# A change to a kernel

A Trainium2 kernel in raw Bass. Each change is traced through the code before it is run; then its result is given, and at the end why.

## The inputs

From the reference program:

~~~python
kernel_name = 'mk_metaformer_d2_conv_nchw128_r2_4f5443'
~~~

The reference program's inputs, by name, type and shape:

~~~text
x: float32 [16, 64, 36, 100]
L0_conv_w_d: float32 [64, 64, 1, 9]
L0_conv_w_u: float32 [64, 64, 1, 9]
L0_conv_w_r: float32 [64, 64, 9, 1]
L0_conv_w_l: float32 [64, 64, 9, 1]
L0_ffn_gate_w: float32 [32, 64]
L0_ffn_gate_b: float32 [32]
L0_ffn_weight1: float32 [32, 65, 256]
L0_ffn_weight2: float32 [32, 257, 64]
L1_conv_w_d: float32 [64, 64, 1, 9]
L1_conv_w_u: float32 [64, 64, 1, 9]
L1_conv_w_r: float32 [64, 64, 9, 1]
L1_conv_w_l: float32 [64, 64, 9, 1]
L1_ffn_W: float32 [64, 64]
L1_ffn_V: float32 [64, 64]
L1_ffn_gamma: float32 [64]
L1_ffn_beta: float32 [64]
~~~

## The kernel

This version passes the check below. Parts that the changes do not touch are left out, as marked.

~~~python
import concourse.bass as bass
from concourse import mybir
from contextlib import ExitStack
B, C, H, W = 16, 64, 36, 100
HB = B // 2
S = H * W
HP, WP = H // 2, W // 2
SLOT = S // 2
HALF = (HB + 1) * SLOT
KT = 9
OFFS = (0, -2, -1, 1, 2)
NO = len(OFFS)
# ... lines 13 to 19 stand in the diff
TC = 120
NTC = S // TC
EDGE = 1
SPLIT_TAPS = 2 * 2 * NO * 128
SPLIT_LINES = 4 * HB * (WP + 2 * EDGE)
# ... lines 25 to 31 left out
def metaformer(nc, x, conv_w, gate_w, gate_b, weight1, weight2, rnn_w, rnn_v, gamma, beta, out, t_dram, x1_dram, x2_dram):
# ... lines 33 to 35 left out
    ds = bass.ds
    with ExitStack() as ctx:
        def sb(name, shape):
            return ctx.enter_context(nc.sbuf_tensor(name, shape, fp32))
        def sem(name):
            return ctx.enter_context(nc.semaphore(name))
        img = sb("img", [128, 2 * HALF])
# ... lines 43 to 56 stand in the diff
        pooled = pooled_bns[0:D1, :]
        bns = pooled_bns[:, 0:NG * 2 * NCH * 6]
        ident = sb("ident", [128, 128])
        centre = sb("centre", [128, 128])
        average = sq[:, 0:128]
        gate_lhg = sb("gate_lhg", [128, 2 * 128])
        gate = gate_lhg[:, :]
# ... lines 64 to 70 stand in the diff
        wbd = sb("wbd", [128, 128])
        gb = sb("gb", [64, 2])
        bnm = sb("bnm", [128, 16])
        fold = sb("fold", [128, 128])
        warm = sb("warm", [1, 1])
        idle = ctx.enter_context(nc.sbuf_tensor("idle", [128, 512], mybir.dt.bfloat16))
        eps = sb("eps", [128, 5])
        ones = sb("ones", [1, B])
        PS = [ctx.enter_context(nc.psum_tensor(f"ps{i}", [128, 512], fp32)) for i in range(8)]
        def half(buf, h):
            return buf[h * 64:(h + 1) * 64]
# ... lines 82 to 90 left out
        stage = [xl[:, 5952 + j * SEG * HB:5952 + (j + 1) * SEG * HB].rearrange("p (t b) -> p t b", b=HB) for j in range(2)]
        swap = [xl[0:64, LEFT + h * HB * WP:LEFT + (h + 1) * HB * WP].rearrange("p (b j) -> p b j", b=HB) for h in range(2)]
        column = [xl[:, LEFT + (2 * WP + h * HP) * HB:LEFT + (2 * WP + (h + 1) * HP) * HB].rearrange("p (b j) -> p b j", b=HB) for h in range(2)]
        taps_part = [split[:, p * 2 * NO * 128:(p + 1) * 2 * NO * 128] for p in range(2)]
        def split_line(h, part):
            n = HB * (WP + 2 * EDGE)
            a = SPLIT_TAPS + (2 * h + part) * n
            return split[:, a:a + n].rearrange("p (b j) -> p b j", b=HB)
# ... lines 99 to 105 stand in the diff
            b, a = (3, e - 28) if e < 31 else (5, 0)
            return slots[0:D1, 1, b, 16 * C + a * HID:16 * C + (a + 1) * HID]
        def w2_at(c, e):
            return slots[:, 1, 1 + 2 * (2 * c + e // 16), (e % 16) * C:(e % 16 + 1) * C]
# ... lines 110 to 115 left out
        setup_dma, consts, gate_t, gate_ready = sem("setup_dma"), sem("consts"), sem("gate_t"), sem("gate_ready")
        centre_ready, pick_ready, spread_ready = sem("centre_ready"), sem("pick_ready"), sem("spread_ready")
        wdma, wtr, wcp, taps_ready = ([sem(f"{n}{l}") for l in range(2)] for n in ("wdma", "wtr", "wcp", "taps_ready"))
        class Norm:
            def __init__(self, n):
                self.loaded = [sem(f"ln{n}_loaded{r}") for r in range(RING)]
                if n > 0:
                    self.stored = [sem(f"ln{n}_stored{r}") for r in range(RING)]
                    self.summed = sem(f"ln{n}_summed")
                    self.mixed = sem(f"ln{n}_mixed")
                if n in (1, 3):
                    self.copied = sem(f"ln{n}_copied")
                    self.taken = sem(f"ln{n}_taken")
                self.centred = sem(f"ln{n}_centred")
                self.squared = sem(f"ln{n}_squared")
                self.var = sem(f"ln{n}_var")
# ... lines 132 to 139 stand in the diff
        state = [[sem(f"state{l}_{h}") for h in range(2)] for l in range(2)]
        hi = [[sem(f"hi{l}_{h}") for h in range(2)] for l in range(2)]
        lo = [[sem(f"lo{l}_{h}") for h in range(2)] for l in range(2)]
        taps_hi, taps_lo = ([sem(f"{n}{l}") for l in range(2)] for n in ("taps_hi", "taps_lo"))
        conv = [[sem(f"conv{l}_{h}") for h in range(2)] for l in range(2)]
        relaid = [[sem(f"relaid{l}_{h}") for h in range(2)] for l in range(2)]
        put_back = [[sem(f"put_back{l}_{h}") for h in range(2)] for l in range(2)]
        top_max, top_found, exp_done, replaced, inverse, kept_top, prob_ready = (
            sem(n) for n in ("top_max", "top_found", "exp_done", "replaced", "inverse", "kept_top", "prob_ready"))
        prob_saved = sem("prob_saved")
# ... lines 150 to 157 stand in the diff
        pool_done = sem("pool_done")
        passed = sem("passed")
        step_mm, step_y, seg_done, x2_in, added, out_st = (
            sem(n) for n in ("step_mm", "step_y", "seg_done", "x2_in", "added", "out_st"))
        staged, filled = sem("staged"), sem("filled")
        SPREAD = (PS[4], PS[7])
# ... lines 164 to 178 left out
        SIDE = (LOW, HIGH)
        FIRST_SLOT = (0, 1)
# ... lines 181 to 199 left out
        SRC = [nat(x), nat(x), nat(t_dram), nat(x1_dram)]
        DST = [None, nat(t_dram), nat(x1_dram), nat(x2_dram)]
        EPS = [EPS_C, EPS_T, EPS_C, EPS_T]
        N2 = 2 * NCH
        def index(u, k):
            g, d, v = u
            return g * N2 + (d * N2 + v * NCH + k)
# ... lines 207 to 239 left out
        def stat_rows(v, k):
            return 2 * v + k % 2, 2 * (k // 2)
        def token_pieces(k):
            a, b = k * CH, (k + 1) * CH
            if b <= SLOT:
                return [(0, 0, a, CH)]
            if a >= SLOT:
                return [(0, 1, a - SLOT, CH)]
            return [(0, 0, a, SLOT - a), (SLOT - a, 1, 0, b - SLOT)]
        def slot_tokens(z, b, a, m):
            return slots[:, z, ds(b, 1), a:a + m].rearrange("p b t -> p (b t)")
        def whole(b):
            return slots[:, :, ds(b, 1), :].rearrange("p z b t -> p z (b t)")
# ... lines 253 to 258 stand in the diff
        def sp_norm(sp, i, meanwhile=None):
            st = ln[i]
            def turn(g, final=False):
                at = [batch(i, (g, v // 2, v % 2)) for v in range(2 if final else 3)]
                if not final:
                    at = [sp.snap(b) for b in at]
                def chunk(t, n, h):
                    v, k = n // NCH, n % NCH
                    return t[h, :, ds(at[v], 1), k * CH:(k + 1) * CH].rearrange("c b t -> c (b t)")
                for n in range(N2):
                    r = n % RING
                    if DST[i] is None:
                        sp.wait_ge(st.centred, g * N2 + (n + 1))
                        own(sp)
                    else:
                        sp.wait_ge(st.summed, g * N2 + (n + 1))
                        for h in range(2):
                            sp.dma_start(chunk(DST[i], n, h), half(sums, h)[:, r * CH:(r + 1) * CH]).then_inc(st.stored[r], 16)
                    if not final or n + RING < N2:
                        for h in range(2):
                            sp.dma_start(half(ring, h)[:, r * CH:(r + 1) * CH], chunk(SRC[i], n + RING, h)
                                         ).then_inc(st.loaded[r], 16)
            for r in range(RING):
                for h in range(2):
                    sp.dma_start(half(ring, h)[:, r * CH:(r + 1) * CH],
                                 SRC[i][h, :, batch(i, (0, 0, 0)), r * CH:(r + 1) * CH]).then_inc(st.loaded[r], 16)
            with sp.Fori(0, NG - 1) as g:
                turn(g)
            turn(NG - 1, final=True)
            if meanwhile:
                meanwhile()
# ... lines 290 to 295 stand in the diff
                         weight1[e0:e0 + n].rearrange("e d h -> d e h")).then_inc(ew_dma, 16)
        def load_b2(sp, e0, n):
            sp.dma_start(b2_at(e0, n).rearrange("p (e o) -> p e o", e=n),
                         weight2[e0:e0 + n, HID:D2, :].rearrange("e p o -> p e o")).then_inc(ew_dma, 16)
        def load_w2(sp, part):
            c, e0 = part // 2, 16 * (part % 2)
            sp.dma_start(slots[:, 1, 1 + 2 * part, 0:16 * C].rearrange("p (e o) -> p e o", e=16),
                         weight2[e0:e0 + 16, c * 128:(c + 1) * 128, :].rearrange("e p o -> p e o")).then_inc(ew_dma, 16)
        def early_weights(sp):
            sp.wait_ge(ln[1].copied, NG * N2)
# ... lines 306 to 312 left out
            sp.wait_ge(prob_ready, 2 * NG)
# ... lines 314 to 321 left out
        def _(sp):
            sp.dma_start(graw[:, :], gate_w).then_inc(setup_dma, 16)
            for q in range(4):
                sp.dma_start(gbias[q * E:(q + 1) * E, :], gate_b.rearrange("(e a) -> e a", a=1)).then_inc(setup_dma, 16)
            sp_taps(sp, 0)
            sp.dma_start(wraw_r[:, 0:64], rnn_w).then_inc(rdma, 16)
# ... lines 328 to 338 stand in the diff
                sp.dma_start(x2b, nat_all(x2_dram)[:, :, ds(i * (BODY * SEG), BODY * SEG)]).then_inc(x2_in, 16)
                sp.wait_ge(added, i * BODY + (BODY + 2))
                sp.dma_start(nat_all(out.rearrange("b c h w -> b c (h w)"))[:, :, ds(i * (BODY * SEG), BODY * SEG)],
                             ob).then_inc(out_st, 16)
            sp.wait_ge(out_st, 16 * (NIT + 1))
        def stage_segment(pool, j, z, t):
            own(pool)
            pool.tensor_copy(stage[j].rearrange("p t b -> p b t"), slots[:, z, 0:HB, ds(t, SEG)]).then_inc(staged, 1)
        @block.gpsimd
        def _(pool):
# ... lines 349 to 365 left out
            alone(pool.memset(pick[:, :], 0.0))
            for h in range(2):
                alone(pool.memset(half(pick, h)[:, 126 + h:127 + h], 1.0 / C))
            ones_at = sums[:, 0:5 * 128]
            alone(pool.memset(ones_at, 0.0))
            pool.sem_inc(pick_ready, 1)
            for v in range(2):
                for k in range(NCH):
                    for h in range(2):
                        q, p = stat_rows(v, k)
# ... lines 376 to 394 stand in the diff
            with pool.Fori(0, SLOT_SEGS // 2 - 1) as q:
                for j in range(2):
                    pool.wait_ge(filled, q * 2 + (j + 1))
                    stage_segment(pool, j, 0, q * (2 * SEG) + (j + 2) * SEG)
            with pool.Fori(0, SLOT_SEGS // 2) as q:
# ... lines 400 to 414 left out
        def pe_norm(pe, i, before=None, after=None, ending=None):
            st = ln[i]
            source = sums if DST[i] is not None else ring
            def phase(units):
                for n in range(NCH):
                    u, k, prev = behind(n, 0, units)
                    if u:
                        r = k % RING
                        if before:
                            for m in ((0, 1) if k == 0 else (k + 1,)):
                                if m < NCH:
                                    before(u, m)
                        if i == 0:
                            pe.wait_ge(st.loaded[r], (ring_use(u, k) + 1) * LANDED)
                        else:
                            pe.wait_ge(st.summed, index(u, k + 1))
                        if k >= RING or prev:
                            pe.wait_ge(st.kept, index(u, k - RING + 1))
                        pe.matmul(PS[r][:, 0:CH], centre[:, :], source[:, r * CH:(r + 1) * CH], start=True, stop=True
                                  ).then_inc(st.centred, 1)
                    u, k, prev = behind(n, SCALE, units)
                    if u:
                        q, p = stat_rows(u[2], k)
                        if i == 0 and k == 0 and not (prev or units[0][1]):
                            pe.wait_ge(spread_ready, 1)
                        if k == 0:
                            pe.wait_ge(st.rstd, units_before(u) * PIECES + PIECES)
                        if k >= 2 or prev:
                            pe.wait_ge(st.normed, index(u, k - 1))
                        for part in range(2):
                            last = pe.matmul(SPREAD[(u[2] * NCH + k) % 2][:, 0:CH], spread[32 * q:32 * q + 32, p * 64:p * 64 + 128],
                                             rparts[32 * q:32 * q + 32, part * CH:(part + 1) * CH],
                                             start=(part == 0), stop=(part == 1))
                        last.then_inc(st.spread, 1)
                    u, k, prev = behind(n, 2, units)
                    if u:
                        q, p = stat_rows(u[2], k)
                        c0 = 126 - 32 * (q % 2) - p
                        j = (u[2] * NCH + k) % 2
                        pe.wait_ge(st.squared, index(u, k + 1))
                        pe.matmul(PS[3][u[2] * 64:(u[2] + 1) * 64, 0:CH], pick[:, c0:c0 + 64], sq[:, j * CH:(j + 1) * CH],
                                  start=(k == 0), stop=(k == NCH - 1)).then_inc(st.var, 1)
                    u, k, prev = behind(n, SCALE + 2, units)
# ... lines 458 to 463 stand in the diff
                    acc = banks[h][:, 0:HB * WP].rearrange("p (b j) -> p b j", b=HB)
                    def products(tap_part, line_part):
                        for d in OFFS:
                            t0 = (k * NO + d + 2) * 128
                            j0, j1 = (0, WP) if abs(d) < 2 else (max(0, -d), min(WP, WP - d))
# ... lines 469 to 496 left out
        def logits(pe, u, k, prev):
# ... lines 498 to 500 left out
            if k >= 2:
                pe.wait_ge(ln[1].taken, g * NCH + (k - 1))
            pe.wait_ge(ln[1].normed, index(u, k + 1))
# ... lines 504 to 506 left out
            last.then_inc(ln[1].mixed, 1)
        def pooling(pe, g):
            for c in range(NTC + 2):
# ... lines 510 to 512 left out
                if c < NTC:
                    bank = PS[5 + c % RING]
                    if c >= RING:
                        pe.wait_ge(tt_ready[(c - RING) % 2], g * (NTC // 2) + ((c - RING) // 2 + 1))
# ... lines 517 to 521 left out
                if c >= 2:
                    m = c - 2
                    pe.wait_ge(tt_ready[m % 2], g * (NTC // 2) + (m // 2 + 1))
                    o = (m % RING) * 384
                    for v in range(2):
                        last = pe.matmul(PS[0][v * 64:(v + 1) * 64, 0:128], tt[:, o + v * 64:o + (v + 1) * 64],
                                         tt[:, o + 128 + v * 128:o + 256 + v * 128], start=(m == 0), stop=(m == NTC - 1))
                    last.then_inc(pool_mm, 1)
            pe.wait_ge(pool_kept, g + 1)
# ... lines 531 to 547 stand in the diff
                pe.wait_ge(ln[3].taken, index(u, k - 1))
            pe.wait_ge(ln[3].normed, index(u, k + 1))
            for o, z, a, m in token_pieces(k):
                last = pe.matmul(PS[5 + n % 2][:, o:o + m], wbd[:, :], slot_tokens(z, batch(3, u), a, m), start=True, stop=True)
            last.then_inc(ln[3].mixed, 1)
# ... lines 553 to 562 left out
        def _(pe):
            pe.wait_ge(consts, 1)
            pe.wait_ge(setup_dma, 80)
            pe.transpose(PS[7][0:C, 0:E], graw[:, :], ident[0:E, 0:E]).then_inc(gate_t, 1)
            pe.wait_ge(rdma, 64)
            pe.wait_ge(gate_ready, 1)
            for a in range(2):
                last = pe.transpose(PS[7][0:64, 64 + a * 64:128 + a * 64], wraw_r[:, a * 64:(a + 1) * 64], ident[0:64, 0:64])
            last.then_inc(rnn_t, 1)
            pe_taps(pe, 0)
# ... lines 573 to 579 stand in the diff
            pe.wait_ge(ew_dma, 16 * 14)
            pv = pooled[:, :].rearrange("p (b e) -> p e b", e=E)
            for e in range(E):
                for c in range(2):
                    last = pe.matmul(PS[e // 16][:, (e % 16) * 32 + c * 16:(e % 16) * 32 + (c + 1) * 16],
                                     w1_at(e)[:, c * 128:(c + 1) * 128], pv[:, e, :], start=True, stop=True)
                if e % 16 == 15:
                    last.then_inc(hid_mm, 1)
            pe_taps(pe, 1)
            eo = PS[2][0:64, :].rearrange("p (b e) -> p e b", e=E)
            for e in range(E):
                if e % 16 == 0:
                    pe.wait_ge(hid_act, e // 16 + 1)
# ... lines 593 to 595 left out
                last = pe.matmul(eo[:, e, :], b2_at(e), ones[:, 0:B], start=False, stop=True)
            last.then_inc(eo_mm, 1)
            pe.wait_ge(outt_ready, 1)
            for g in range(NG):
# ... lines 600 to 606 stand in the diff
            pe.wait_ge(bn_dve, 1)
            pe.matmul(PS[7][:, 0:1], fold[:, :], bnm[:, 0:1], start=True, stop=True).then_inc(bn_pe, 1)
            pe.wait_ge(bn_dve, 2)
            pe.matmul(PS[7][:, 2:3], fold[:, :], bnm[:, 3:4], start=True, stop=True).then_inc(bn_pe, 1)
# ... lines 611 to 650 left out
        def act_relayout(act, l):
            SWAPS = 3
            def pair_part(h, side, m, row):
                rows = img[SIDE[side][0]:SIDE[side][1], h * HALF:(h + 1) * HALF].rearrange("p (b m x) -> p b m x", m=HP, x=W)
                s0 = FIRST_SLOT[l]
# ... lines 656 to 699 left out
        def column_at(l, h, x):
            s0 = FIRST_SLOT[l]
            return cols_view(ALL, h)[:, s0:s0 + HB, :, ds(x, 1)].rearrange("p b j x -> p b (j x)")
        def act_norm(act, i, copy=False, ending=None):
            st = ln[i]
            def natural(u, k):
                r = k % RING
                if k >= RING or u[1] or u[2]:
                    act.wait_ge(st.stored[r], ring_use(u, k) * LANDED)
                    own(act)
                slot = batch(i, u) + FIRST_SLOT[i // 2]
                for h in range(2):
                    for hp in range(2):
                        rows = half(sums, h)[:, r * CH:(r + 1) * CH].rearrange("p (r j v) -> p r v j", j=WP, v=2)
                        src = cols_view(SIDE[hp], h)[:, ds(slot, 1), k * (CH_ROWS // 2):(k + 1) * (CH_ROWS // 2), :]
                        last = act.activation(rows[:, hp::2, :, :], src.rearrange("p b j (v x) -> p (b j) v x", v=2), ACT.Copy)
                last.then_inc(st.copied, 1)
            def phase(units):
                for n in range(NCH):
                    u, k, prev = behind(n, 0, units)
                    if u and copy:
                        natural(u, k)
                    u, k, prev = behind(n, 1, units)
                    if u:
                        j = (u[2] * NCH + k) % 2
                        act.wait_ge(st.centred, index(u, k + 1))
                        if k >= 2 or prev:
                            act.wait_ge(st.var, index(u, k - 1))
                        act.activation(sq[:, j * CH:(j + 1) * CH], PS[k % RING][:, 0:CH], ACT.Square).then_inc(st.squared, 1)
                        act.activation(xl[:, u[2] * S + k * CH:u[2] * S + (k + 1) * CH], PS[k % RING][:, 0:CH], ACT.Copy
                                       ).then_inc(st.kept, 1)
# ... lines 731 to 739 stand in the diff
                last = act.activation(spare[:, z, a:a + m], PS[5 + k % 2][:, o:o + m], ACT.Identity, bias=gbias[:, 0:1])
            last.then_inc(ln[1].taken, 1)
        def route(act, g):
            for k in range(NCH):
# ... lines 744 to 747 left out
            act.activation(whole(2 * g), spare, ACT.Exp, bias=stat[:, 0:1], accum_out=stat[:, 1:2]).then_inc(exp_done, 1)
# ... lines 749 to 752 left out
            act.activation(tt_pool, PS[0][:, 0:128], ACT.Copy).then_inc(pool_kept, 1)
# ... lines 754 to 759 left out
            act.wait_ge(prob_saved, g + 1)
            own(act)
        def sums_stored(eng, g):
            for r in range(RING):
                eng.wait_ge(ln[1].stored[r], g * (LANDED * N2 // RING) + LANDED * N2 // RING)
            own(eng)
        def take_transposed(eng, g, c, move):
            eng.wait_ge(transposed, g * NTC + (c + 1))
            if c >= RING:
                eng.wait_ge(pool_mm, g * NTC + (c - RING + 1))
            move(tt[:, (c % RING) * 384:(c % RING + 1) * 384], PS[5 + c % RING][0:TC, 0:384]).then_inc(tt_ready[c % 2], 1)
        @block.scalar
        def _(act):
# ... lines 773 to 779 stand in the diff
            for j in range(2):
# ... lines 781 to 791 stand in the diff
            act.wait_ge(rnn_ready, 1)
            act.activation(warm[:, :], ones[0:1, 0:1], ACT.Sigmoid)
            with act.Fori(0, NIT) as i:
# ... lines 795 to 819 left out
        def dve_norm(dve, i, later=None, ending=None):
            st = ln[i]
            def total(u, k):
                r = k % RING
                dve.wait_ge(st.loaded[r], (ring_use(u, k) + 1) * LANDED)
                if i == 2:
                    if k >= RING or u[1] or u[2]:
                        dve.wait_ge(st.stored[r], ring_use(u, k) * LANDED)
                    dve.wait_ge(st.mixed, index(u, k + 1))
                    add = PS[5 + (u[2] * NCH + k) % 2][:, 0:CH]
                else:
                    dve.wait_ge(st.copied, index(u, k + 1))
                    add = sums[:, r * CH:(r + 1) * CH]
                dve.tensor_tensor(sums[:, r * CH:(r + 1) * CH], add, ring[:, r * CH:(r + 1) * CH], ALU.add).then_inc(st.summed, 1)
            def scale(u, k, at):
                c0 = u[2] * S + k * CH
                xc, rs = xl[:, c0:c0 + CH], SPREAD[(u[2] * NCH + k) % 2][:, 0:CH]
                dve.wait_ge(st.spread, index(u, k + 1))
                if i in (0, 2):
                    for h in range(2):
                        for wp in range(2):
                            dst = rows_view(SIDE[wp], h)[:, ds(at, 1), k * CH_ROWS:(k + 1) * CH_ROWS, :]
                            parity = (lambda t: half(t, h).rearrange("p (r j e) -> p r j e", j=WP, e=2)[:, :, :, wp])
                            last = dve.tensor_tensor(dst.rearrange("p b r j -> p (b r) j"), parity(xc), parity(rs), ALU.mult)
                elif i == 1:
                    last = dve.tensor_tensor(xc, xc, rs, ALU.mult)
                else:
                    for o, z, a, c in token_pieces(k):
                        last = dve.tensor_tensor(slot_tokens(z, batch(i, u), a, c), xc[:, o:o + c], rs[:, o:o + c], ALU.mult)
                last.then_inc(st.normed, 1)
            def phase(units):
# ... lines 851 to 855 left out
                for n in range(NCH):
# ... lines 857 to 861 left out
                    if v:
                        w0, w1 = CH * piece // PIECES, CH * (piece + 1) // PIECES
                        done = units_before(v) * PIECES + (piece + 1)
                        r0, high, low = half(rstd, v[2])[:, w0:w1], half(rparts, v[2])[:, w0:w1], half(rparts, v[2])[:, CH + w0:CH + w1]
                        dve.wait_ge(st.std, units_before(v) + 1)
                        dve.reciprocal(r0, r0).then_inc(st.inverse, 1)
# ... lines 868 to 873 left out
                    if v:
                        dve.wait_ge(st.inverse, done)
                        own(dve)
                        dve.tensor_copy(high, r0).then_inc(st.high, 1)
                    u, k, _ = behind(n, SCALE + 3, units)
                    if u and later:
                        later(u, k)
                    if v:
                        dve.wait_ge(st.high, done)
# ... lines 883 to 888 stand in the diff
            dve.max(top8[:, :], spare).then_inc(top_max, 1)
            dve.wait_ge(top_max, g + 1)
            dve.tensor_scalar(stat[:, 0:1], top8[:, 0:1], -1.0, None, ALU.mult).then_inc(top_found, 1)
            other = slots[:, :, 1, :]
            dve.match_replace(other, top8[:, :], spare, GONE).then_inc(replaced, 1)
            dve.wait_ge(exp_done, g + 1)
            own(dve)
            dve.reciprocal(stat[:, 2:3], stat[:, 1:2]).then_inc(inverse, 1)
            dve.wait_ge(replaced, g + 1)
            own(dve)
            def keep_top(z):
                dve.scalar_tensor_tensor(out=spare[:, z], in0=other[:, z], scalar=GONE / 2, in1=whole(2 * g)[:, z],
                                         op0=ALU.is_lt, op1=ALU.mult).then_inc(kept_top, 1)
            def scale(z):
                dve.wait_ge(kept_top, g * 2 + (z + 1))
                if z == 0:
                    dve.wait_ge(inverse, g + 1)
                own(dve)
                dve.tensor_scalar(spare[:, z], spare[:, z], stat[:, 2:3], None, ALU.mult).then_inc(prob_ready, 1)
# ... lines 908 to 921 left out
        def row_at(l, h, r):
            s0 = FIRST_SLOT[l]
# ... lines 924 to 970 left out
        def bn_take(dve, u, k):
            g, d, v = u
            dve.wait_ge(ln[3].mixed, index(u, k + 1))
# ... lines 974 to 976 left out
        def _(dve):
            dve.wait_ge(consts, 1)
            dve.tensor_tensor(centre[:, :], ident[:, :], average[:, :], ALU.subtract).then_inc(centre_ready, 1)
            dve.wait_ge(gate_t, 1)
            for v in range(2):
                for h in range(2):
                    c0 = v * 128 + v * 64 + h * E
                    last = dve.tensor_copy(half(gate, h)[:, c0:c0 + E], PS[7][0:C, 0:E])
            last.then_inc(gate_ready, 1)
            dve.wait_ge(rnn_t, 1)
            for h in range(2):
# ... lines 988 to 1008 stand in the diff
                ins.then_inc(bn_step, 1)
                dve.wait_ge(bn_step, n)
            dve.wait_ge(ln[3].taken, NG * N2)
# ... lines 1012 to 1014 left out
            dve.scalar_tensor_tensor(out=bnm[:, 3:4], in0=bnm[:, 2:3], scalar=bnm[:, 2:3], in1=bnm[:, 1:2],
                                     op0=ALU.mult, op1=ALU.add).then_inc(bn_dve, 1)
# ... lines 1017 to 1021 left out
            dve.tensor_scalar(wrow, wraw_r[:, 0:64], bnm[0:64, 6:7], None, ALU.mult).then_inc(bn_dve, 1)
# ... lines 1023 to 1032 left out
            with dve.Fori(0, NIT) as i:
                dve.wait_ge(x2_in, i * 16 + 16)
                dve.wait_ge(out_st, i * 16 + 16)
                for s in range(BODY):
                    dve.wait_ge(seg_done, i * BODY + (s + 2))
                    dve.tensor_tensor(ob[:, :, s * SEG:(s + 1) * SEG], x2b[:, :, s * SEG:(s + 1) * SEG], yb[0:64, s % 2, :, :],
                                      ALU.add).then_inc(added, 1)
# ... lines 1040 to 1062 left out
~~~

## The check

Each version is built for the chip and then run in the instruction-level simulator with its race detector on. The run must end, and the outputs must be finite and agree with the reference within bounds. A version can fail by a data race, a semaphore race, a deadlock, NaN or inf, wrong values, a read of memory that it has not written, or a refusal by the build. The simulator fills memory that was never written with NaN and refuses most reads of bytes that still belong to an earlier tile.

## Change 1, to the kernel above

~~~diff
--- before.py
+++ after.py
@@ -13,7 +13,9 @@
 CH_ROWS = 4
 CH = CH_ROWS * W
 NCH = H // CH_ROWS
+UNIT = 2 * CH
 RING = 3
+SQUARES = 8
 LANDED = 2 * 16
 E, D1, HID, D2, TOPK = 32, C + 1, 256, 257, 8
 NG = 4
@@ -43,14 +45,16 @@
         with nc.sbuf_tensor("split", [128, SPLIT_TAPS + SPLIT_LINES], fp32r) as split:
             pass
         xl = sb("xl", [128, 2 * S])
-        ring = sb("ring", [128, RING * CH])
+        ring = sb("ring", [128, RING * UNIT])
         sq = sb("sq", [128, 2 * CH])
-        sums = sb("sums", [128, RING * CH])
+        sums = sb("sums", [128, RING * UNIT])
         rparts = ctx.enter_context(nc.sbuf_tensor("rparts", [128, 2 * CH], fp32r))
-        rstd = sb("rstd", [128, CH])
+        rstd = sb("rstd", [128, 2 * CH])
         pick = sb("pick", [128, 254])
         spread = ctx.enter_context(nc.sbuf_tensor("spread", [128, 5 * 128], fp32r))
         taps = sb("taps", [128, 4 * NO * 128])
+        spread32 = sb("spread32", [128, 5 * 128])
+        squares = [xl[:, j * CH:(j + 1) * CH] for j in range(SQUARES)]
         tt = sums[0:TC, 0:RING * 384]
         tt_pool = sq[:, 0:128]
         pooled_bns = sb("pooled_bns", [128, B * E])
@@ -64,7 +68,7 @@
         gbias = sb("gbias", [128, 1])
         top8 = sb("top8", [128, TOPK])
         stat = sb("stat", [128, 8])
-        lhg = gate_lhg[:, :]
+        lhw = gate_lhg[:, :]
         graw = sb("graw", [E, C])
         vt = sb("vt", [65, 64])
         wraw_r = sb("wraw_r", [64, 128])
@@ -99,7 +103,6 @@
         def line_pairs(h, part, a=0, b=WP):
             return split_line(h, part)[:, :, EDGE + a:EDGE + b]
         slots = img[:, :].rearrange("p (z b t) -> p z b t", z=2, b=HB + 1)
-        lh = slots[:, 0, 1, 0:2 * NG * 128]
         def w1_at(e):
             if e < 28:
                 return slots[0:D1, 0, 1 + 2 * (e // 7), (e % 7) * HID:(e % 7 + 1) * HID]
@@ -132,8 +135,9 @@
                 self.kept = sem(f"ln{n}_kept")
                 self.std = sem(f"ln{n}_std")
                 self.inverse = sem(f"ln{n}_inverse")
-                self.high = sem(f"ln{n}_high")
-                self.rstd = sem(f"ln{n}_rstd")
+                if n in (1, 3):
+                    self.high = sem(f"ln{n}_high")
+                    self.rstd = sem(f"ln{n}_rstd")
                 self.spread = sem(f"ln{n}_spread")
                 self.normed = sem(f"ln{n}_normed")
         ln = [Norm(i) for i in range(4)]
@@ -150,8 +154,8 @@
         transposed, pool_mm, pool_kept, pool_tr, pool_read = (
             sem(n) for n in ("transposed", "pool_mm", "pool_kept", "pool_tr", "pool_read"))
         tt_ready = [sem(f"tt_ready{j}") for j in range(2)]
-        ew_dma, hid_mm, hid_act, eo_mm, outt_ready, lh_zero, lh_tr, lh_ready, lhg_ready = (
-            sem(n) for n in ("ew_dma", "hid_mm", "hid_act", "eo_mm", "outt_ready", "lh_zero", "lh_tr", "lh_ready", "lhg_ready"))
+        ew_dma, hid_mm, hid_act, eo_mm, outt_ready, lh_tr, lh_ready = (
+            sem(n) for n in ("ew_dma", "hid_mm", "hid_act", "eo_mm", "outt_ready", "lh_tr", "lh_ready"))
         rdma, rnn_t, rnn_w_ready, bn_pe, bn_dve, bn_step, rnn_ready = (
             sem(n) for n in ("rdma", "rnn_t", "rnn_w_ready", "bn_pe", "bn_dve", "bn_step", "rnn_ready"))
         bn_std = sem("bn_std")
@@ -253,6 +257,24 @@
         spare = slots[:, :, HB, :]
         def own(eng):
             eng.sem_inc(passed, 1)
+        UNITS = NG * NCH
+        LAG = NCH + 3
+        XC = {0: (0, 1, 2, 4), 2: (0, 1, 2)}
+        VAR, MIX, SPREAD32 = 3, (4, 5), (6, 7)
+        def group_of(i, n):
+            g, k = n // NCH, n % NCH
+            return (g if i == 0 else NG - 1 - g), k
+        def unit_of(buf, r):
+            return buf[:, r * UNIT:(r + 1) * UNIT]
+        def parity_of(t, wp):
+            return t.rearrange("p (r j e) -> p r j e", j=WP, e=2)[:, :, :, wp]
+        def rows_of(i, n, h):
+            g, k = group_of(i, n)
+            s0 = FIRST_SLOT[i // 2] + 2 * g
+            rows = img[:, h * HALF:(h + 1) * HALF].rearrange("p (b x) -> p b x", b=HB + 1)
+            return rows[:, s0:s0 + 2, k * CH // 2:(k + 1) * CH // 2]
+        def pair(t):
+            return t.rearrange("p (v x) -> p v x", v=2)
         NIT = S // (BODY * SEG)
         SLOT_SEGS = SLOT // SEG
         block = ctx.enter_context(nc.Block())
@@ -290,6 +312,28 @@
             if DST[i] is not None:
                 for r in range(RING):
                     sp.wait_ge(st.stored[r], LANDED * NG * (N2 // RING))
+        def sp_row_norm(sp, i):
+            st = ln[i]
+            def tokens(t, n, h):
+                g, k = group_of(i, n)
+                return t[h, :, 2 * g:2 * g + 2, k * CH:(k + 1) * CH]
+            def load(n):
+                for h in range(2):
+                    sp.dma_start(pair(half(unit_of(ring, n % RING), h)), tokens(SRC[i], n, h)).then_inc(st.loaded[n % RING], 16)
+            for n in range(RING):
+                load(n)
+            for n in range(UNITS):
+                if DST[i] is None:
+                    sp.wait_ge(st.centred, 2 * n + 2)
+                else:
+                    sp.wait_ge(st.summed, 2 * n + 2)
+                    for h in range(2):
+                        sp.dma_start(tokens(DST[i], n, h), pair(half(unit_of(sums, n % RING), h))).then_inc(st.stored[n % RING], 16)
+                if n + RING < UNITS:
+                    load(n + RING)
+            if DST[i] is not None:
+                for r in range(RING):
+                    sp.wait_ge(st.stored[r], LANDED * UNITS // RING)
         def load_w1(sp, e0, n):
             slot = slots[0:D1, 0, 1 + 2 * (e0 // 7), 0:n * HID] if e0 < 28 else slots[0:D1, 1, 3 if n > 1 else 5, 16 * C:16 * C + n * HID]
             sp.dma_start(slot.rearrange("p (e h) -> p e h", e=n),
@@ -328,11 +372,11 @@
             sp.dma_start(wraw_r[:, 64:128], rnn_v).then_inc(rdma, 16)
             sp.dma_start(gb[:, 0:1], gamma.rearrange("(e a) -> e a", a=1)).then_inc(rdma, 16)
             sp.dma_start(gb[:, 1:2], beta.rearrange("(e a) -> e a", a=1)).then_inc(rdma, 16)
-            sp_norm(sp, 0)
+            sp_row_norm(sp, 0)
             sp_norm(sp, 1, meanwhile=lambda: early_weights(sp))
             sp.wait_ge(pool_read, NG)
             sp_taps(sp, 1)
-            sp_norm(sp, 2)
+            sp_row_norm(sp, 2)
             sp_norm(sp, 3)
             sp.wait_ge(rnn_ready, 1)
             with sp.Fori(0, NIT) as i:
@@ -376,19 +420,12 @@
                         part = ones_at[:, p * 64 + h * 64:p * 64 + (h + 1) * 64]
                         alone(pool.affine_select(out=part, in_=part, compare_op=ALU.not_equal, fill=1.0, base=-(32 * q + p + h),
                                                  pattern=[[0, 64]], channel_multiplier=1))
-            pool.tensor_copy(spread[:, :], ones_at).then_inc(spread_ready, 1)
+            pool.tensor_copy(spread[:, :], ones_at)
+            pool.tensor_copy(spread32[:, :], ones_at).then_inc(spread_ready, 1)
             with pool.Fori(0, NG) as g:
                 pool.wait_ge(prob_ready, g * 2 + 2)
                 own(pool)
                 pool.tensor_copy(whole(2 * g), spare).then_inc(prob_saved, 1)
-            pool.wait_ge(eo_mm, 1)
-            pool.memset(lh, 0.0).then_inc(lh_zero, 1)
-            pool.wait_ge(lh_ready, 1)
-            pool.tensor_copy(lhg[:, :], lh[:, (NG - 1) * 256:NG * 256]).then_inc(lhg_ready, 1)
-            with pool.Fori(0, NG - 1) as g:
-                pool.wait_ge(ln[2].summed, g * N2 + N2)
-                own(pool)
-                pool.tensor_copy(lhg[:, :], lh[:, ds(g * -256 + (NG - 2) * 256, 256)]).then_inc(lhg_ready, 1)
             pool.wait_ge(rnn_ready, 1)
             for j in range(2):
                 stage_segment(pool, j, 0, j * SEG)
@@ -458,6 +495,71 @@
                     if u and after:
                         after(u, k, prev)
             pipeline(pe, i, phase, ending)
+        def pe_row_norm(pe, i):
+            st = ln[i]
+            def mix(n):
+                g, k = group_of(i, n)
+                for v in range(2):
+                    if n:
+                        pe.wait_ge(st.summed, 2 * n + v - 1)
+                    for h in range(2):
+                        q = 2 * v + h
+                        for o, z, a, m in token_pieces(k):
+                            last = pe.matmul(PS[MIX[v]][h * 64:(h + 1) * 64, o:o + m], lhw[32 * q:32 * q + 32, g * 64:(g + 1) * 64],
+                                             slots[32 * q:32 * q + 32, z, 2 * g, a:a + m], start=True, stop=True)
+                    last.then_inc(st.mixed, 1)
+            def spread_out(n):
+                g, k = n // NCH, n % NCH
+                p = 2 * (k // 2)
+                if k == 0:
+                    pe.wait_ge(st.inverse, g + 1)
+                for h in range(2):
+                    q = 2 * (k % 2) + h
+                    if n:
+                        pe.wait_ge(st.normed, 2 * n + h - 1)
+                    pe.matmul(PS[SPREAD32[h]][:, 0:CH], spread32[32 * q:32 * q + 32, p * 64:p * 64 + 128],
+                              rstd[32 * q:32 * q + 32, (g % 2) * CH:(g % 2 + 1) * CH], start=True, stop=True).then_inc(st.spread, 1)
+            def take_mean(n):
+                if DST[i] is None:
+                    pe.wait_ge(st.loaded[n % RING], (n // RING + 1) * LANDED)
+                else:
+                    pe.wait_ge(st.summed, 2 * n + 2)
+                source = unit_of(ring if DST[i] is None else sums, n % RING)
+                for h in range(2):
+                    j = 2 * n + h
+                    if j >= len(XC[i]):
+                        pe.wait_ge(st.kept, j - len(XC[i]) + 1)
+                    for wp in range(2):
+                        last = pe.matmul(PS[XC[i][j % len(XC[i])]][wp * 64:(wp + 1) * 64, 0:CH].rearrange("p (r j) -> p r j", j=WP),
+                                         half(centre, h)[:, h * 64:(h + 1) * 64], parity_of(half(source, h), wp), start=True, stop=True)
+                    last.then_inc(st.centred, 1)
+            def variances(n):
+                g, k = n // NCH, n % NCH
+                if k % 2 == 0 and k < NCH - 1:
+                    return
+                pe.wait_ge(st.squared, 2 * n + 2)
+                if k == 1 and g:
+                    pe.wait_ge(st.std, g)
+                for m in ((n - 1, n) if k % 2 else (n,)):
+                    km = m % NCH
+                    c0 = 126 - 2 * (km // 2)
+                    for h in range(2):
+                        q = 2 * (km % 2) + h
+                        pe.matmul(PS[VAR][32 * q:32 * q + 32, 0:CH], pick[:, c0:c0 + 32], squares[(2 * m + h) % SQUARES],
+                                  start=(km < 2), stop=(km >= NCH - 2)).then_inc(st.var, 1)
+            if i == 2:
+                pe.wait_ge(lh_ready, 1)
+                pe.wait_ge(prob_saved, NG)
+                mix(0)
+            for n in range(UNITS + LAG):
+                if n >= LAG:
+                    spread_out(n - LAG)
+                if i == 2 and n + 1 < UNITS:
+                    mix(n + 1)
+                if n < UNITS:
+                    take_mean(n)
+                if 0 < n <= UNITS:
+                    variances(n - 1)
         def pe_rows(pe, l, k):
             def step(s, banks):
                 for h in range(2):
@@ -531,17 +633,6 @@
             own(pe)
             pe.transpose(PS[1][:, 0:128], tt_pool, ident[:, :]).then_inc(pool_tr, 1)
             pe.wait_ge(pool_read, g + 1)
-        def mixture(pe, u, k):
-            g, d, v = u
-            n = v * NCH + k
-            if n == 0:
-                pe.wait_ge(lhg_ready, g + (d + 1))
-            if n >= 2:
-                pe.wait_ge(ln[2].summed, index(u, k - 1))
-            for o, z, a, m in token_pieces(k):
-                last = pe.matmul(PS[5 + n % 2][:, o:o + m], lhg[:, (1 - v) * 128:(2 - v) * 128],
-                                 slot_tokens(z, g * -2 + (HB - 2 - 2 * d), a, m), start=True, stop=True)
-            last.then_inc(ln[2].mixed, 1)
         def rnn_input(pe, u, k, prev):
             n = u[2] * NCH + k
             if k >= 2 or prev:
@@ -573,7 +664,8 @@
             pe.wait_ge(wcp[0], 6)
             pe.wait_ge(centre_ready, 1)
             pe.wait_ge(pick_ready, 1)
-            pe_norm(pe, 0)
+            pe.wait_ge(spread_ready, 1)
+            pe_row_norm(pe, 0)
             pe_layer(pe, 0)
             pe.wait_ge(gate_ready, 1)
             pe_norm(pe, 1, after=lambda *at: logits(pe, *at), ending=lambda g: pooling(pe, g))
@@ -600,7 +692,7 @@
                 last = pe.transpose(PS[3][:, g * 64:(g + 1) * 64], outt[:, g * 128:(g + 1) * 128], ident[0:64, 0:64])
             last.then_inc(lh_tr, 1)
             pe.wait_ge(wcp[1], 6)
-            pe_norm(pe, 2, before=lambda u, k: mixture(pe, u, k))
+            pe_row_norm(pe, 2)
             pe_layer(pe, 1)
             pe.wait_ge(rnn_w_ready, 1)
             pe_norm(pe, 3, after=lambda *at: rnn_input(pe, *at))
@@ -731,9 +823,28 @@
                     u, k, prev = behind(n, 3, units)
                     if u and k == NCH - 1:
                         act.wait_ge(st.var, index(u, NCH))
-                        act.activation(half(rstd, u[2]), half(PS[3], u[2])[:, 0:CH], ACT.Sqrt, bias=half(eps, u[2])[:, i:i + 1]
+                        act.activation(half(rstd, u[2])[:, 0:CH], half(PS[3], u[2])[:, 0:CH], ACT.Sqrt, bias=half(eps, u[2])[:, i:i + 1]
                                        ).then_inc(st.std, 1)
             pipeline(act, i, phase, ending)
+        def act_row_norm(act, i):
+            st = ln[i]
+            for n in range(UNITS + 2):
+                if n < UNITS:
+                    for h in range(2):
+                        j = 2 * n + h
+                        xc = PS[XC[i][j % len(XC[i])]][:, 0:CH]
+                        act.wait_ge(st.centred, j + 1)
+                        if j >= SQUARES:
+                            act.wait_ge(st.var, j - SQUARES + 1)
+                        act.activation(squares[j % SQUARES], xc, ACT.Square).then_inc(st.squared, 1)
+                        act.activation(rows_of(i, n, h), pair(xc), ACT.Copy).then_inc(st.kept, 1)
+                m = n - 2
+                if m >= 0 and m % NCH == NCH - 1:
+                    g = m // NCH
+                    act.wait_ge(st.var, 2 * m + 2)
+                    if g >= 2:
+                        act.wait_ge(st.spread, 2 * NCH * (g - 1))
+                    act.activation(rstd[:, (g % 2) * CH:(g % 2 + 1) * CH], PS[VAR][:, 0:CH], ACT.Sqrt, bias=eps[:, i:i + 1]).then_inc(st.std, 1)
         def take_logits(act, g, k):
             act.wait_ge(ln[1].mixed, g * NCH + (k + 1))
             for o, z, a, m in token_pieces(k):
@@ -773,7 +884,7 @@
             act.wait_ge(setup_dma, 80)
             act.wait_ge(consts, 1)
             act.wait_ge(taps_ready[0], 1)
-            act_norm(act, 0)
+            act_row_norm(act, 0)
             split_taps(act, 0)
             act_layer(act, 0)
             act_norm(act, 1, copy=True, ending=lambda g: route(act, g))
@@ -781,11 +892,11 @@
                 act.wait_ge(hid_mm, j + 1)
                 act.activation(hidden[:, j * 512:(j + 1) * 512], PS[j][:, :], ACT.Gelu).then_inc(hid_act, 1)
             act.wait_ge(taps_ready[1], 1)
-            act_norm(act, 2)
+            act_row_norm(act, 2)
             split_taps(act, 1)
             act_layer(act, 1)
             for r in range(RING):
-                act.wait_ge(ln[2].stored[r], LANDED * NG * (N2 // RING))
+                act.wait_ge(ln[2].stored[r], LANDED * UNITS // RING)
             act_norm(act, 3, copy=True)
             act.wait_ge(bn_pe, 2)
             act.activation(bnm[0:64, 4:5], PS[7][0:64, 2:3], ACT.Sqrt, bias=eps[0:64, 4:5]).then_inc(bn_std, 1)
@@ -883,6 +994,35 @@
                         own(dve)
                         dve.tensor_tensor(low, r0, high, ALU.subtract).then_inc(st.rstd, 1)
             pipeline(dve, i, phase, ending)
+        def dve_row_norm(dve, i):
+            st = ln[i]
+            def total(n):
+                r = n % RING
+                dve.wait_ge(st.loaded[r], (n // RING + 1) * LANDED)
+                if n >= RING:
+                    dve.wait_ge(st.stored[r], n // RING * LANDED)
+                    dve.wait_ge(st.centred, 2 * (n - RING) + 2)
+                for v in range(2):
+                    dve.wait_ge(st.mixed, 2 * n + v + 1)
+                    dve.tensor_tensor(unit_of(sums, r)[:, v * CH:(v + 1) * CH], PS[MIX[v]][:, 0:CH],
+                                      unit_of(ring, r)[:, v * CH:(v + 1) * CH], ALU.add).then_inc(st.summed, 1)
+            def scale(n):
+                for h in range(2):
+                    dve.wait_ge(st.spread, 2 * n + h + 1)
+                    rows = rows_of(i, n, h)
+                    dve.wait_ge(st.kept, 2 * n + h + 1)
+                    dve.tensor_tensor(rows, rows, pair(PS[SPREAD32[h]][:, 0:CH]), ALU.mult).then_inc(st.normed, 1)
+            def invert(g):
+                r0 = rstd[:, (g % 2) * CH:(g % 2 + 1) * CH]
+                dve.wait_ge(st.std, g + 1)
+                dve.reciprocal(r0, r0).then_inc(st.inverse, 1)
+            for n in range(UNITS + LAG):
+                if i == 2 and n < UNITS:
+                    total(n)
+                if n >= LAG:
+                    scale(n - LAG)
+                if n >= 3 and n % NCH == 2:
+                    invert(n // NCH - 1)
         def dve_route(dve, g):
             dve.wait_ge(ln[1].taken, g * NCH + NCH)
             own(dve)
@@ -988,21 +1128,15 @@
                 dve.tensor_copy(half(wbd, h)[:, h * 64:(h + 1) * 64], PS[7][0:64, 64:128])
             dve.tensor_copy(vt[0:64, :], PS[7][0:64, 128:192]).then_inc(rnn_w_ready, 1)
             dve_taps(dve, 0)
-            dve_norm(dve, 0)
+            dve_row_norm(dve, 0)
             dve_layer(dve, 0)
             dve_norm(dve, 1, ending=lambda g: dve_route(dve, g))
             dve_taps(dve, 1)
             dve.wait_ge(eo_mm, 1)
             dve.tensor_copy(outt, PS[2][0:64, :]).then_inc(outt_ready, 1)
-            dve.wait_ge(lh_zero, 1)
             dve.wait_ge(lh_tr, 1)
-            for g in range(NG):
-                for v in range(2):
-                    for h in range(2):
-                        p, c0 = v * 64 + h * E, (2 * g + v) * 128 + h * 64
-                        last = dve.tensor_copy(lh[p:p + E, c0:c0 + 64], PS[3][p:p + E, g * 64:(g + 1) * 64])
-            last.then_inc(lh_ready, 1)
-            dve_norm(dve, 2)
+            dve.tensor_copy(lhw, PS[3][:, 0:NG * 64]).then_inc(lh_ready, 1)
+            dve_row_norm(dve, 2)
             dve_layer(dve, 1)
             dve_norm(dve, 3, later=lambda u, k: bn_take(dve, u, k))
             def link(ins, n):
~~~

### Trace

1. The hunks in order:
   - Constants: `UNIT = 800`, `SQUARES = 8`.
   - SBUF: `ring` and `sums` grow to 2400 columns and `rstd` to 800. `spread32` is a new fp32 tensor, and `squares` is a view of `xl` columns 0 to 3199.
   - `lhg` becomes `lhw`, and the view `lh` goes.
   - `Norm` keeps `high` and `rstd` only for norms 1 and 3. `lh_zero` and `lhg_ready` go.
   - Helpers: `rows_of`, `parity_of`, `XC`, bank 3 for variance, banks 4 and 5 for the mixture, banks 6 and 7 for the spread.
   - SP: `sp_row_norm` serves norms 0 and 2.
   - Pool: a second copy of `ones_at` goes into `spread32`; the `lh` work is removed.
   - PE: `pe_row_norm`; `mixture` is removed.
   - ACT: the Sqrt of `act_norm` is narrowed to `[:, 0:CH]`; `act_row_norm` is added, and the final `stored` wait is restated.
   - DVE: `dve_row_norm`; one copy into `lhw` replaces the small copies.

2. Space, in bytes per partition. `img` 129600, `xl` 28800, `ring` 9600, `sq` 3200, `sums` 9600, `rparts` 3200 and `rstd` 3200 give 187200. `pick` 1016, `spread` 2560, `taps` 10240, `spread32` 2560 and `pooled_bns` 2048 give 205624. `ident`, `centre` and `gate_lhg` add 2048. `gbias`, `top8`, `stat`, `graw`, `vt` and `wraw_r` add 1092. `wbd`, `gb`, `bnm`, `fold`, `warm`, `idle`, `eps` and `ones` add 2208, for a total of 210972. The Trainium skill's SBUF page gives about 208 KiB usable, or 212992. The total fits by about 2000 bytes, which exceeds the rounding of the few small tensors.

3. Loads and shapes. `tokens` is [64, 2, 400], and `pair(half(unit_of(ring, r), h))` is [64, 2, 400]. Two DMAs give 32 = `LANDED` per unit. At n = 0 SP waits `centred` 2 before loading unit 3 into slot 0. At n = 32 it loads unit 35; after that nothing is loaded. For norm 2 each slot receives 12 units, so `LANDED * UNITS // RING` = 384 = 12 * 32. This agrees.

4. Centring. The source half is [64, 800]. `parity_of` makes it [64, 8, 50], and the output columns 0:400 are viewed as [8, 50]. K is 64 from partition h*64, and the output starts at partition 0 or 64. The result row is wp*64 + c and the column is v*200 + r*50 + j. `rows_of` takes [128, 2, 200] at column k*200 of each slot, which is the row-major side layout of the old `rows_view(SIDE[wp], h)`. The layouts agree.

5. Variance rows. For km, `c0 = 126 - 2*(km//2)`, and `pick` has 1/64 at columns 126 and 127 for the low and high halves. The output row is therefore 32q + 2*(km//2) + wp, with q = 2*(km % 2) + h. Starts are at km 0 (q 0, 1) and km 1 (q 2, 3). Stops are at km 8 and km 7. Each quadrant has its own zero region by the Trainium skill's PSUM page, so the interleaved groups do not clear one another. All 128 rows are written, and unused rows hold 0, giving a finite reciprocal provided `eps` is positive; its fill is left out.

6. Do the waits close a cycle? PE at n = 9 issues `variances(8)`, bringing `var` to 18. ACT at n = 10 waits `var` 18 and raises `std` to 1. DVE at n = 11 waits `std` 1 and inverts. PE at n = 12 waits `inverse` 1. For norm 2, DVE at n = 11 needs `mixed` 24 from `mix(11)`, issued at PE n = 10, before the wait at 12. ACT at n = 28 waits `spread` 18, reached at PE n = 20. At the tail, PE n = 47 needs `inverse` 4, raised by DVE at n = 38 after ACT n = 37. No cycle appears.

7. Reuse of memory. Square j waits `var` j - 7, so the reader of the same `squares` slot is done. Bank XC reuse waits `kept`, which follows the Square on ACT's in-order queue. `spread_out(1)` waits `normed` 1 for bank 6 and 2 for bank 7. DVE `total(n)` waits `stored` and `centred` for the old `sums` slot. `rstd` of group g waits the spreads of g - 2. In norm 2, group 3 writes slots 7 and 8 while `mix` reads slot 6. Group 2 writes slots 5 and 6 only after group 3's mixtures have been summed. `split` overlays `xl`, and ACT's last Sqrt waits `var` 72 before `split_taps`. These close.

8. Mixture operands. `lhw` row 32q + e with q = 2v + h comes from the old copy's `p = v * 64 + h * E`, and columns g*64 match `PS[3]`. `lh_ready` guards the read, and it also precedes the use of bank 3 for variance. The removed `lh_zero` and `lhg_ready` have lost their printed waits with them.

9. Who writes the ones that `spread_out` reads? The new read is `spread32[32 * q:32 * q + 32, p * 64:p * 64 + 128]` with `q = 2 * (k % 2) + h` and `p = 2 * (k // 2)`. It needs ones at row 32q + p + wp, columns p*64 + wp*64 onward.
   The build loop is unchanged: `q, p = stat_rows(v, k)` returns `2 * v + k % 2, 2 * (k // 2)`.
   - p = 0 (k = 0, 1): v = 0 and 1 give q = 0, 1, 2, 3. All four are filled.
   - p = 2, 4 and 6 each have an even and an odd k, so again all four are filled.
   - p = 8: NCH is 9, so only k = 8 exists. The filled q are 0 (v = 0) and 2 (v = 1).
   The new reader at k = 8 uses q = 0 for h = 0 and q = 1 for h = 1.

10. Could q = 1, p = 8 be filled another way? It would need rows 40 and 41 at columns 512 to 639. `alone(pool.memset(ones_at, 0.0))` zeroes them. Each `affine_select` touches only columns p*64 + h*64 of its own p, so columns 512 to 639 receive ones only at rows 8, 9, 72 and 73. `pool.tensor_copy(spread32[:, :], ones_at)` follows directly. The block is zero for q = 1.

11. Consequence. For k = 8, h = 1 the product in `PS[7]` is zero over all 400 columns. `scale` then executes `dve.tensor_tensor(rows, rows, pair(PS[SPREAD32[h]][:, 0:CH]), ALU.mult)`, so image rows 32 to 35 of the upper eight images become zero instead of normalised values. This occurs in norm 0 for every group at n = 8, 17, 26 and 35, and again in norm 2. The zeros are finite and synchronised. The convolution then reads them, and `t_dram` and the following stages inherit the error.

12. Ranking. The missing ones are certain on every schedule and affect a ninth of the tokens of half the images. The space, the waits and the buffer reuse closed, and nothing printed raises an earlier build or race failure. The forecast is a run that ends with finite but wrong outputs.

Verdict before the run: it gives wrong values (chance of passing: 3 in 100).

### Result

The version deadlocked.

~~~text
DeadlockException: Deadlock detected!
simulate(): machine quiescent with 6 timeline(s) still parked — deadlock:
  The program has branches, so an instruction said to be still to come may never run.
  Core 0: DVE is stuck at I-8227 (Reciprocal, kernel.py:1018): ln0_std (Sem122) is 4 and must be >= 5. Everything found on this core that adds to it has run; ACT I-5208 (Activation, kernel.py:847) is the last in program order.
  Core 0: PE is stuck at I-2025 (RegisterMove, just before kernel.py:571): taps_lo0 (Sem196) is 0 and must be >= 1. DVE I-8250 (TensorTensor, kernel.py:1102) would add 1, but comes 17 instructions after I-8227, where DVE is stuck.
  Core 0: SP is stuck at I-10496 (FusedRegOps, just before kernel.py:298): ln1_summed (Sem132) is 0 and must be >= 1. DVE I-8566 (TensorTensor, kernel.py:944) would add 1, but comes 142 instructions after I-8227, where DVE is stuck; 17 more instructions would add to it.
  Core 0: PL is stuck at I-1415 (EventSemaphore, just before kernel.py:428): prob_ready (Sem216) is 0 and must be >= 2. DVE I-8785 (TensorScalarPtr, kernel.py:1047) would add 1, but comes 238 instructions after I-8227, where DVE is stuck; 1 more instruction would add to it.
  Core 0: ACT is stuck at I-5214 (EventSemaphore, just before kernel.py:754): state0_0 (Sem182) is 0 and must be >= 37. DVE I-8229 (EventSemaphore, just before kernel.py:1096) would add 1, but comes 1 instruction after I-8227, where DVE is stuck; 11 more instructions would add to it.
~~~

## Trying a fix

The message puts DVE at the `Reciprocal` of norm 0, where `ln0_std` is 4 and 5 is required. `dve_row_norm` runs n from 0 to UNITS + LAG - 1 = 47. Its added condition `n >= 3 and n % NCH == 2` holds at 11, 20, 29, 38 and 47, so it also calls `invert(4)`. ACT issues one Sqrt per group, four in all. The other five parked engines wait for work behind DVE. The repair must end the inversions with group 3 at n = 38; a fifth Sqrt would have no group. Norm 2 shares the loop. Separately, steps 9 to 11 find missing ones for q = 1, p = 8. The build loop must supply them, since `variances` puts those statistics in that quadrant.

~~~diff
--- before.py
+++ after.py
@@ -415,5 +415,5 @@
             pool.sem_inc(pick_ready, 1)
             for v in range(2):
-                for k in range(NCH):
+                for k in range(NCH + 1):
                     for h in range(2):
                         q, p = stat_rows(v, k)
@@ -1022,5 +1022,5 @@
                 if n >= LAG:
                     scale(n - LAG)
-                if n >= 3 and n % NCH == 2:
+                if 3 <= n < UNITS + 3 and n % NCH == 2:
                     invert(n // NCH - 1)
         def dve_route(dve, g):
~~~

The bound leaves inversions at n = 11, 20, 29 and 38, matching four Sqrt instructions. The extra k = 9 gives q = 1 and 3 with p = 8, inside the 640 columns; norms 1 and 3 read only q = 0 and 2 there, so their products stay unchanged. No space is added. The left-out body of `alone` likely accepts four more calls. Norm 2 has not yet run, so a race or wrong value there may still show, but its counts close. Chance of passing: 77 in 100.

The patched version passed the check.

The run confirms both hunks together, in norms 0 and 2, though not on a chip; neither was tested alone. The patch cures the fault and gives up no overlap. The added ones at q = 3, p = 8 have no reader. "The other five parked engines" overstates the message: it counts 6 timelines but shows four engines besides DVE. That `alone` accepts four more calls was a guess at left-out lines.

## Why change 1 failed

The rule is one of totals: a wait above the sum of all increments never ends, whatever the order. `act_row_norm` stops raising `std` after m = 35, the last of the hits 8, 17, 26 and 35. Before the change `dve.reciprocal` stood under `if v:` with its count taken from `units_before(v)`, so an inversion was tied to a unit and not to a bare trip number. A chip would hang too: the Trainium skill's page on debugging hangs lists unsatisfiable semaphore waits as a cause.

The second fault has its own rule: a reader's quadrant and column block must be among those that the constant's writer fills. No run showed it alone.

The trace in hindsight. Step 6 failed. It wrote "DVE at n = 38 after ACT n = 37. No cycle appears", taking the fourth inversion for the last. A search for cycles missed a wait with no producer. The same step says PE n = 47 needs `inverse` 4; `spread_out(27)` at n = 39 does, and n = 47 has k = 8 with no such wait.

Step 12's "nothing printed raises an earlier build or race failure" left hangs resting on step 6, so its statement that the waits closed and its forecast of a run that ends were false. Steps 9 to 11 found a real second fault, which the patched version does not have: its k = 9 adds q = 1 and q = 3 at p = 8. In the kernel before the change `pe_norm` read only the q that `stat_rows` gave, 0 or 2 at k = 8. The wrong values were not run to an output, since norm 0 hangs first.

To carry over. When a software pipeline's loop is lengthened by a lag, list every n at which each periodic guard fires up to the final trip, and compare the highest wait with the total of the producer's increments.
